# Layer-1 output mix rewritten as a paired scan, with the vector engine's second-layer work reordered to match

A Trainium2 kernel in raw Bass, reviewed for correctness before it was run.

## The reference

~~~python
import numpy as np
import jax
import jax.numpy as jnp
def _softmax(x, axis=-1):
    return jax.nn.softmax(x, axis=axis)
def _gelu(x):
    return jax.nn.gelu(x, approximate=True)
def _silu(x):
    return jax.nn.silu(x)
def _sigmoid(x):
    return jax.nn.sigmoid(x)
def _layernorm(x, axis=-1, eps=1e-05):
    m = jnp.mean(x, axis=axis, keepdims=True)
    v = jnp.var(x, axis=axis, keepdims=True)
    return (x - m) / jnp.sqrt(v + eps)
def _scatter_add(tgt, idx, src, axis=0):
    return tgt.at[idx].add(src)
def _segment_sum(src, seg, n):
    return jax.ops.segment_sum(src, seg, n)
kernel_name = 'mk_cond_resid_d2_seqx_r4_062244'
def setup_inputs(seed: int=0):
    np.random.seed(seed)
    _w = jnp.asarray
    def _rec_inputs():
        import jax
        import jax.numpy as jnp
        _rk = jax.random.key(seed)
        x = -0.000125 + 0.9999 * jax.random.normal(jax.random.fold_in(_rk, 1), (8, 512, 256), jnp.float32)
        _lenS = 512 - jax.random.randint(jax.random.fold_in(_rk, 7), (8,), 0, max(1, 512 // 4) + 1, jnp.int32)
        _lenS2 = 512 - jax.random.randint(jax.random.fold_in(_rk, 8), (8,), 0, max(1, 512 // 4) + 1, jnp.int32)
        cond_1024 = -0.00493535 + 1.00056 * jax.random.normal(jax.random.fold_in(_rk, 11), (8, 256), jnp.float32)
        return (x, cond_1024)
    x, cond_1024 = _rec_inputs()
    def _L0_cond_setup():
        import jax, jax.numpy as jnp
        import numpy as np
        import math
        D = 256
        H = 256
        key = jax.random.key(seed)
        k1, k2, k3, k4 = jax.random.split(key, 4)
        x = jax.random.normal(k1, (64, 128, D), dtype=jnp.float32)
        h0 = jax.random.normal(k2, (64, H), dtype=jnp.float32)
        Wx = jax.random.normal(k3, (D, 4 * H), dtype=jnp.float32) / math.sqrt(D)
        Wh = jax.random.normal(k4, (H, 4 * H), dtype=jnp.float32) / math.sqrt(H)
        b = jnp.zeros((4 * H,), dtype=jnp.float32)
        return {'x': x, 'h0': h0, 'Wx': Wx, 'Wh': Wh, 'b': b}
    _L0_cond_all = _L0_cond_setup()
    _L0_cond_in = {k: v for k, v in _L0_cond_all.items() if k in ('Wx', 'Wh', 'b')}
    del _L0_cond_all
    def _L1_cond_setup():
        import jax, jax.numpy as jnp
        import numpy as np
        INPUT_DIM = 256
        LATENT_DIM = 256
        key = jax.random.key(seed)
        ks = jax.random.split(key, 8)
        B, T = (64, 128)
        concat_dim = INPUT_DIM + LATENT_DIM
        s = lambda fan_in: 1.0 / np.sqrt(fan_in)
        return {'x': jax.random.normal(ks[0], (B, T, INPUT_DIM), dtype=jnp.float32), 'h0': jax.random.normal(ks[1], (B, LATENT_DIM), dtype=jnp.float32), 'w_W': jax.random.uniform(ks[2], (concat_dim, 2 * LATENT_DIM), jnp.float32, -s(concat_dim), s(concat_dim)), 'w_b': jax.random.uniform(ks[3], (2 * LATENT_DIM,), jnp.float32, -s(concat_dim), s(concat_dim)), 'wx_W': jax.random.uniform(ks[4], (INPUT_DIM, LATENT_DIM), jnp.float32, -s(INPUT_DIM), s(INPUT_DIM)), 'wx_b': jax.random.uniform(ks[5], (LATENT_DIM,), jnp.float32, -s(INPUT_DIM), s(INPUT_DIM)), 'wh_W': jax.random.uniform(ks[6], (LATENT_DIM, LATENT_DIM), jnp.float32, -s(LATENT_DIM), s(LATENT_DIM)), 'wh_b': jax.random.uniform(ks[7], (LATENT_DIM,), jnp.float32, -s(LATENT_DIM), s(LATENT_DIM))}
    _L1_cond_all = _L1_cond_setup()
    _L1_cond_in = {k: v for k, v in _L1_cond_all.items() if k in ('w_W', 'w_b', 'wx_W', 'wx_b', 'wh_W', 'wh_b')}
    del _L1_cond_all
    return {'x': x, 'cond_1024': cond_1024, 'L0_cond_Wx': _L0_cond_in['Wx'], 'L0_cond_Wh': _L0_cond_in['Wh'], 'L0_cond_b': _L0_cond_in['b'], 'L1_cond_w_W': _L1_cond_in['w_W'], 'L1_cond_w_b': _L1_cond_in['w_b'], 'L1_cond_wx_W': _L1_cond_in['wx_W'], 'L1_cond_wx_b': _L1_cond_in['wx_b'], 'L1_cond_wh_W': _L1_cond_in['wh_W'], 'L1_cond_wh_b': _L1_cond_in['wh_b']}
def reference(x, cond_1024, L0_cond_Wx, L0_cond_Wh, L0_cond_b, L1_cond_w_W, L1_cond_w_b, L1_cond_wx_W, L1_cond_wx_b, L1_cond_wh_W, L1_cond_wh_b):
    import jax
    import jax.numpy as jnp
    def _L0_cond_ref(x, h0, Wx, Wh, b):
        import jax, jax.numpy as jnp
        import numpy as np
        import math
        D = 256
        H = 256
        Hdim = h0.shape[1]
        xW = jnp.einsum('ntd,dk->ntk', x, Wx) + b
        c0 = jnp.zeros_like(h0)
        def step(carry, xw_t):
            prev_h, prev_c = carry
            a = xw_t + prev_h @ Wh
            i = jax.nn.sigmoid(a[:, :Hdim])
            f = jax.nn.sigmoid(a[:, Hdim:2 * Hdim])
            o = jax.nn.sigmoid(a[:, 2 * Hdim:3 * Hdim])
            g = jnp.tanh(a[:, 3 * Hdim:])
            next_c = f * prev_c + i * g
            next_h = o * jnp.tanh(next_c)
            return ((next_h, next_c), next_h)
        xW_t = jnp.swapaxes(xW, 0, 1)
        _, hs = jax.lax.scan(step, (h0, c0), xW_t)
        hn = jnp.swapaxes(hs, 0, 1)
        return hn
    def _L1_cond_ref(x, h0, w_W, w_b, wx_W, wx_b, wh_W, wh_b):
        import jax, jax.numpy as jnp
        import numpy as np
        INPUT_DIM = 256
        LATENT_DIM = 256
        xT = jnp.swapaxes(x, 0, 1)
        def step(h, x_t):
            fused = jax.nn.sigmoid(jnp.concatenate([x_t, h], axis=-1) @ w_W + w_b)
            hidden_state, output_state = jnp.split(fused, 2, axis=-1)
            memory_state = x_t @ wx_W + wx_b + hidden_state * (h @ wh_W + wh_b)
            h_new = output_state * h + (1.0 - output_state) * jnp.tanh(memory_state)
            return (h_new, h_new)
        _, hs = jax.lax.scan(step, h0, xT)
        return jnp.swapaxes(hs, 0, 1)
    x = x + _L0_cond_ref(x, cond_1024, L0_cond_Wx, L0_cond_Wh, L0_cond_b)
    x = x + _L1_cond_ref(x, cond_1024, L1_cond_w_W, L1_cond_w_b, L1_cond_wx_W, L1_cond_wx_b, L1_cond_wh_W, L1_cond_wh_b)
    return x
_drawn_inputs = setup_inputs
def setup_inputs(seed=0):
    import zlib
    import numpy as np
    out = dict(_drawn_inputs(seed))
    spreads = {'L0_cond_b': (0.0, 0.1)}
    factors = {'L1_cond_w_b': 8.0, 'L1_cond_wh_b': 3.902}
    for name, (base, spread) in spreads.items():
        noise = np.random.default_rng([zlib.crc32(name.encode()), seed]).standard_normal(out[name].shape)
        drawn = base * np.exp(spread * noise) if base else spread * noise
        out[name] = jnp.asarray(drawn.astype(out[name].dtype))
    for name, factor in factors.items():
        out[name] = (out[name] * factor).astype(out[name].dtype)
    return out
~~~

## The kernel before

This version passed the check below.

~~~python
import concourse.bass as bass
from concourse import mybir
from contextlib import ExitStack
def recurrent_layers(nc, x, state0, wx0, wh0, wx1, wh1, biases, out):
    F32 = mybir.dt.float32
    F16 = mybir.dt.float16
    ALU = mybir.AluOpType
    ACT = mybir.ActivationFunctionType
    AX = mybir.AxisListType
    P = 128
    STEPS = 512
    B = 8
    K = 2
    S = K * B
    PART = 2
    SP = K * PART * B
    CH = 4
    CHUNK = CH * S
    BODY = 2 * CH
    LAG = BODY
    M0, M1 = 8, 6
    G, I, F, O = [6, 7], [0, 1], [2, 3], [4, 5]
    HID, OUT, CAND, MEM = [0, 1], [2, 3], [4, 5], [4, 5]
    VS = 64.0
    WS = 64.0
    ACC = VS * WS
    ctx = ExitStack()
    with ctx:
        def sb(name, shape, dt=F32):
            return ctx.enter_context(nc.sbuf_tensor(name, shape, dt))
        def sem(name):
            return ctx.enter_context(nc.semaphore(name))
        xs = sb("xs", [P, STEPS * S])
        stage = sb("stage", [P, 2 * K * (M0 + M1) * P])
        WCOLS = {"wx0": M0 * P, "wh0": M0 * P, "wx1": M1 * P, "wh1": M1 * P}
        wparts = {n: sb(n + "_parts", [P, PART, K, c], F16) for n, c in WCOLS.items()}
        NB, LOW = M0 + M1 + K, 32
        bias = sb("bias", [2 * LOW, P])
        bias_rows = sb("bias_rows", [2 * LOW, P], F16)
        full = sb("full", [2 * LOW, NB, CH, B], F16)
        chosen = sb("chosen", [2 * LOW, NB, CH, B], F16)
        cond = sb("cond", [P, S])
        x_parts = sb("x_parts", [P, 2, CH, K, PART, B], F16)
        x1_parts = sb("x1_parts", [P, 2, CH, K, PART, B], F16)
        h0_parts = sb("h0_parts", [P, K, PART, B], F16)
        h1_parts = sb("h1_parts", [P, K, PART, B], F16)
        h0_all = sb("h0_all", [P, BODY, S])
        h1_all = sb("h1_all", [P, BODY, S])
        z_g = sb("z_g", [P, S])
        z_i = sb("z_i", [P, S])
        z_f = sb("z_f", [P, S])
        z_o = sb("z_o", [P, S])
        g_new = sb("g_new", [P, S])
        i_gate = sb("i_gate", [P, S])
        o_gate = sb("o_gate", [P, S])
        cell_pairs = [sb(f"cell_pairs{i}", [P, 2 * S + 2]) for i in range(2)]
        f_pairs = sb("f_pairs", [P, 2 * S])
        t_cell = sb("t_cell", [P, S])
        z_hid = sb("z_hid", [P, S])
        z_out = sb("z_out", [P, S])
        mem_pairs = sb("mem_pairs", [P, 2, CH, S, 2])
        hid_pairs = sb("hid_pairs", [P, 2 * S])
        mem = sb("mem", [P, 2 * S])
        u_gate = sb("u_gate", [P, S])
        keep = sb("keep", [P, S])
        fresh = sb("fresh", [P, S])
        t_mem = sb("t_mem", [P, S])
        new = sb("new", [P, S])
        def bank(name):
            return ctx.enter_context(nc.psum_tensor(name, [P, 512], F32))
        WIDTH = CH * PART * B
        b_i = [bank(f"b_i_out_mem{i}") for i in range(2)]
        b_f = [bank(f"b_f_cand{i}") for i in range(2)]
        b_g = [bank(f"b_g_hid{i}") for i in range(2)]
        b_o = [bank(f"b_o{i}") for i in range(2)]
        BANKS = [(b_i, 3 * K), (b_f, 2 * K), (b_g, 2 * K), (b_o, K)]
        def cols(banks, first, tiles):
            return [t[:, first * WIDTH:(first + tiles) * WIDTH]
                    .rearrange("p (t m q b) -> p t m q b", t=CH, m=tiles, q=PART) for t in banks]
        s_i, s_out, s_mem = cols(b_i, 0, K), cols(b_i, K, K), cols(b_i, 2 * K, K)
        s_f, s_cand = cols(b_f, 0, K), cols(b_f, K, K)
        s_g, s_hid = cols(b_g, 0, K), cols(b_g, K, K)
        s_o = cols(b_o, 0, K)
        dma_x0, dma_x, dma_small = sem("dma_x0"), sem("dma_x"), sem("dma_small")
        dma_w = {n: sem("dma_" + n) for n in WCOLS}
        out_stored = sem("out_stored")
        rows_zero, full_set, chosen_ready = sem("rows_zero"), sem("full_set"), sem("chosen_ready")
        hi_ready, lo_ready = sem("hi_ready"), sem("lo_ready")
        factors_zero = sem("factors_zero")
        bias_split, bias_ready = sem("bias_split"), sem("bias_ready")
        state_hi, state_ready = sem("state_hi"), sem("state_ready")
        h0_ready, h0_whole = sem("h0_ready"), sem("h0_whole")
        g_summed, i_summed, f_summed, o_summed = sem("g_summed"), sem("i_summed"), sem("f_summed"), sem("o_summed")
        z_g_ready, z_i_ready, z_f_ready, z_o_ready = sem("z_g_ready"), sem("z_i_ready"), sem("z_f_ready"), sem("z_o_ready")
        gi_ready, cell_tanh = sem("gi_ready"), sem("cell_tanh")
        cell_terms, cell_ready = sem("cell_terms"), sem("cell_ready")
        h1_ready, h1_whole = sem("h1_ready"), sem("h1_whole")
        hid_summed, cand_summed, out_summed = sem("hid_summed"), sem("cand_summed"), sem("out_summed")
        z_hid_ready, z_out_ready = sem("z_hid_ready"), sem("z_out_ready")
        mem_terms = sem("mem_terms")
        out_gate_ready, mem_tanh = sem("out_gate_ready"), sem("mem_tanh")
        mem_ready, new_ready = sem("mem_ready"), sem("new_ready")
        x_hi, x_split, x_used = sem("x_hi"), sem("x_split"), sem("x_used")
        x1_ready, x1_hi, x1_split, x1_used = sem("x1_ready"), sem("x1_hi"), sem("x1_split"), sem("x1_used")
        mem_summed, xm_ready, out_ready = sem("mem_summed"), sem("xm_ready"), sem("out_ready")
        STAGE_AT, at = {}, 0
        for n, c in WCOLS.items():
            STAGE_AT[n] = at
            at += K * c
        def staged(n):
            return stage[:, STAGE_AT[n]:STAGE_AT[n] + K * WCOLS[n]].rearrange("p (k c) -> p k c", k=K)
        SPLITS = [("wx0", 0, 4 * K * P), ("wh0", 0, 4 * K * P), ("wx1", 0, 3 * K * P), ("wh1", 0, 3 * K * P)]
        DONE = {n: 1 + max(i for i, s in enumerate(SPLITS) if s[0] == n) for n in WCOLS}
        FIRST = 16
        block = ctx.enter_context(nc.Block())
        LOOP_FROM, LOOP_TO = 2 * BODY, STEPS - BODY
        def slots(eng, slot, twice=False):
            for t in range(LOOP_FROM):
                slot(0, 0, t)
            with eng.Fori(LOOP_FROM // BODY, LOOP_TO // BODY, 1) as turn:
                base, base_c = eng.snap(turn * BODY), eng.snap(turn * (BODY // CH))
                more = [eng.snap(turn * (2 * BODY))] if twice else []
                for t in range(BODY):
                    slot(base, base_c, t, *more)
            for t in range(LOOP_TO, STEPS + LAG + 1):
                slot(0, 0, t)
        def when(base, t):
            return None if not isinstance(base, int) else t
        def chunk_of(c0, c):
            return xs[:, bass.ds(c0 * CHUNK + c * CHUNK, CHUNK)]
        def pair(t, par, q):
            return t[:, par].rearrange("p t k q b -> p q (t k) b")[:, q]
        def odd(t):
            return t[:, :].rearrange("p (s two) -> p s two", two=2)[:, :, 1]
        def cell_of(t):
            return cell_pairs[t % 2][:, 1:1 + 2 * S].rearrange("p (s two) -> p s two", two=2)[:, :, 0]
        @block.sync
        def _(sp):
            def rows(a, lo, hi):
                return a[:, lo:hi]
            sp.dma_start(staged("wx0"), wx0).then_inc(dma_w["wx0"], 16)
            sp.dma_start(xs[:, 0:FIRST * S], rows(x, 0, FIRST * S)).then_inc(dma_x0, 16)
            sp.dma_start(staged("wh0"), wh0).then_inc(dma_w["wh0"], 16)
            sp.dma_start(staged("wx1"), wx1).then_inc(dma_w["wx1"], 16)
            sp.dma_start(staged("wh1"), wh1).then_inc(dma_w["wh1"], 16)
            sp.dma_start(xs[:, FIRST * S:], rows(x, FIRST * S, STEPS * S)).then_inc(dma_x, 16)
            W = BODY * S
            with sp.Fori(0, STEPS // BODY, 1) as n:
                sp.wait_ge(out_ready, n * 2 + 2)
                sp.dma_start(out[:, bass.ds(n * W, W)], xs[:, bass.ds(n * W, W)]).then_inc(out_stored, 16)
            sp.wait_ge(out_stored, 16 * (STEPS // BODY))
        @block.gpsimd
        def _(pool):
            pool.dma_start(cond[:, :], state0).then_inc(dma_small, 16)
            for at in (0, LOW):
                pool.dma_start(bias[at:at + NB, :], biases).then_inc(dma_small, 16)
            pool.memset(bias_rows[:, :], 0.0).then_inc(rows_zero, 1)
            pool.memset(f_pairs[:, :], 0.0)
            pool.memset(hid_pairs[:, :], 0.0).then_inc(factors_zero, 1)
            pool.memset(full[:, :, :, :], VS).then_inc(full_set, 1)
            pool.wait_ge(full_set, 1)
            for at in (0, LOW):
                pool.affine_select(out=chosen[at:at + LOW], in_=full[at:at + LOW], compare_op=ALU.is_equal, fill=0.0,
                                   base=0, pattern=[[-1, NB], [0, CH], [0, B]], channel_multiplier=1).then_inc(chosen_ready, 1)
        @block.scalar
        def _(act):
            def x_high(c, b4):
                act.activation(pair(x_parts, c % 2, 0), chunk_of(b4, c).rearrange("p (a b) -> p a b", b=B),
                               ACT.Copy, scale=VS).then_inc(x_hi, 1)
            act.wait_ge(dma_x0, 16)
            for c in range(2):
                x_high(c, 0)
            for n, lo, hi in SPLITS:
                act.wait_ge(dma_w[n], 16)
                act.activation(wparts[n][:, 0, :, lo:hi], staged(n)[:, :, lo:hi], ACT.Copy, scale=WS).then_inc(hi_ready, 1)
            act.wait_ge(factors_zero, 1)
            def tanh(out_, in_, scale=1 / ACC):
                return act.activation(out_, in_, ACT.Tanh, scale=scale)
            def sigmoid(out_, in_, scale=1 / ACC):
                return act.activation(out_, in_, ACT.Sigmoid, scale=scale)
            def slot(base, b4, t):
                n = when(base, t)
                u = t - LAG
                c, tt = t // CH, t % CH
                l0 = n is None or n < STEPS
                l1 = n is None or LAG <= n < STEPS + LAG
                if l0:
                    act.wait_ge(z_g_ready, base + t + 1)
                    tanh(g_new[:, :], z_g[:, :])
                    act.wait_ge(z_i_ready, base + t + 1)
                    sigmoid(i_gate[:, :], z_i[:, :]).then_inc(gi_ready, 1)
                    act.wait_ge(z_f_ready, base + t + 1)
                    sigmoid(odd(f_pairs), z_f[:, :]).then_inc(cell_terms, 1)
                    act.wait_ge(z_o_ready, base + t + 1)
                    sigmoid(o_gate[:, :], z_o[:, :])
                    act.wait_ge(cell_ready, base + t + 1)
                    tanh(t_cell[:, :], cell_of(t + 1), 1.0).then_inc(cell_tanh, 1)
                if l1:
                    act.wait_ge(z_hid_ready, base + u + 1)
                    sigmoid(odd(hid_pairs), z_hid[:, :]).then_inc(mem_terms, 1)
                if l1:
                    act.wait_ge(z_out_ready, base + u + 1)
                    sigmoid(u_gate[:, :], z_out[:, :]).then_inc(out_gate_ready, 1)
                    sigmoid(fresh[:, :], z_out[:, :], -1 / ACC)
                    act.wait_ge(mem_ready, base + u + 1)
                    tanh(t_mem[:, :], odd(mem)).then_inc(mem_tanh, 1)
                if tt == 1 and (n is None or c + 2 < STEPS // CH):
                    act.wait_ge(x_used, b4 + c + 1)
                    x_high(c + 2, b4)
                if tt == 0 and (n is None or 1 <= c <= STEPS // CH):
                    if n is None or c > 2:
                        act.wait_ge(x1_used, b4 + c - 2)
                    act.wait_ge(x1_ready, b4 + c)
                    act.activation(pair(x1_parts, (c - 1) % 2, 0), chunk_of(b4, c - 1).rearrange("p (a b) -> p a b", b=B),
                                   ACT.Copy, scale=VS).then_inc(x1_hi, 1)
            slots(act, slot)
        @block.vector
        def _(dve):
            V = nc.vector
            def parts(t, q):
                return t.rearrange("p k q b -> p q k b")[:, q]
            def add_parts(z, sums, done):
                V.tensor_reduce(z.rearrange("p (m b) -> p m b", b=B), sums.rearrange("p m q b -> p m b q"),
                                AX.X, ALU.add).then_inc(done, 1)
            def heads(t):
                return t.rearrange("p (k b) -> p k b", k=K)
            def pairs_of(t):
                return cell_pairs[t % 2][:, 1:1 + 2 * S].rearrange("p (s two) -> p s two", two=2)
            def steps_of(t, c):
                first = (c % 2) * CH
                return t[:, first:first + CH, :].rearrange("p t s -> p (t s)")
            dve.wait_ge(dma_small, 48)
            for pairs in cell_pairs:
                V.memset(pairs[:, :], 0.0)
            c3 = heads(cond[:, :])
            V.tensor_scalar_mul(parts(h0_parts, 0), c3, VS)
            V.tensor_scalar_mul(parts(h1_parts, 0), c3, VS)
            V.tensor_scalar_mul(h1_all[:, (LAG - 1) % BODY, :], cond[:, :], VS).then_inc(state_hi, 1)
            dve.wait_ge(rows_zero, 1)
            V.tensor_scalar_mul(bias_rows[0:NB, :], bias[0:NB, :], WS)
            V.tensor_scalar_mul(bias_rows[LOW:LOW + NB, :], bias[LOW:LOW + NB, :], WS).then_inc(bias_split, 1)
            dve.wait_ge(state_hi, 1)
            for h in (h0_parts, h1_parts):
                V.scalar_tensor_tensor(out=parts(h, 1), in0=c3, scalar=VS, in1=parts(h, 0),
                                       op0=ALU.mult, op1=ALU.subtract).then_inc(state_ready, 1)
            dve.wait_ge(bias_split, 1)
            V.scalar_tensor_tensor(out=bias_rows[LOW:LOW + NB, :], in0=bias[LOW:LOW + NB, :], scalar=WS,
                                   in1=bias_rows[LOW:LOW + NB, :], op0=ALU.mult, op1=ALU.subtract).then_inc(bias_ready, 1)
            def low(i):
                n, lo, hi = SPLITS[i]
                dve.wait_ge(hi_ready, i + 1)
                for k in range(K):
                    ins = V.scalar_tensor_tensor(out=wparts[n][:, 1, k, lo:hi], in0=staged(n)[:, k, lo:hi], scalar=WS,
                                                 in1=wparts[n][:, 0, k, lo:hi], op0=ALU.mult, op1=ALU.subtract)
                ins.then_inc(lo_ready, 1)
            def x_low(c, b4):
                dve.wait_ge(x_hi, b4 + c + 1)
                V.scalar_tensor_tensor(out=pair(x_parts, c % 2, 1),
                                       in0=chunk_of(b4, c).rearrange("p (a b) -> p a b", b=B), scalar=VS,
                                       in1=pair(x_parts, c % 2, 0), op0=ALU.mult, op1=ALU.subtract).then_inc(x_split, 1)
            dve.wait_ge(dma_x0, 16)
            for c in range(2):
                x_low(c, 0)
            for i in range(len(SPLITS)):
                low(i)
            dve.wait_ge(dma_x, 16)
            def slot(base, b4, t, base2=0):
                n = when(base, t)
                u = t - LAG
                i0, i1 = t % BODY, (t - 1) % BODY
                c, tt = t // CH, t % CH
                l0 = n is None or n < STEPS
                l1 = n is None or LAG <= n < STEPS + LAG
                l1_before = n is None or LAG < n <= STEPS + LAG
                more_x = n is None or c + 2 < STEPS // CH
                have_x1 = n is None or 1 <= c <= STEPS // CH
                g0, g1 = c % 2, (c - LAG // CH) % 2
                if l1_before:
                    dve.wait_ge(mem_tanh, base + u)
                    V.scalar_tensor_tensor(out=new[:, :], in0=fresh[:, :], scalar=VS, in1=t_mem[:, :],
                                           op0=ALU.mult, op1=ALU.mult).then_inc(new_ready, 1)
                    dve.wait_ge(new_ready, base + u)
                    V.tensor_tensor(parts(h1_parts, 0), heads(new[:, :]), heads(keep[:, :]), ALU.add)
                    V.tensor_tensor(h1_all[:, i1, :], new[:, :], keep[:, :], ALU.add).then_inc(h1_whole, 1)
                if l0:
                    dve.wait_ge(g_summed, base + t + 1)
                    add_parts(z_g[:, :], s_g[g0][:, tt], z_g_ready)
                    dve.wait_ge(i_summed, base + t + 1)
                    add_parts(z_i[:, :], s_i[g0][:, tt], z_i_ready)
                if l1_before:
                    dve.wait_ge(h1_whole, base + u)
                    V.tensor_tensor(parts(h1_parts, 1), heads(h1_all[:, i1, :]), parts(h1_parts, 0),
                                    ALU.subtract).then_inc(h1_ready, 1)
                if l0:
                    dve.wait_ge(f_summed, base + t + 1)
                    add_parts(z_f[:, :], s_f[g0][:, tt], z_f_ready)
                here = chunk_of(b4, c - 1) if have_x1 else None
                if tt == 0 and have_x1:
                    V.tensor_tensor(here, steps_of(h0_all, c - 1), here, ALU.add).then_inc(x1_ready, 1)
                if tt == 1 and have_x1:
                    dve.wait_ge(x1_hi, b4 + c)
                    V.scalar_tensor_tensor(out=pair(x1_parts, (c - 1) % 2, 1), in0=here.rearrange("p (a b) -> p a b", b=B),
                                           scalar=VS, in1=pair(x1_parts, (c - 1) % 2, 0), op0=ALU.mult,
                                           op1=ALU.subtract).then_inc(x1_split, 1)
                if tt == 2 and more_x:
                    x_low(c + 2, b4)
                if (tt == 3 and (n is None or 3 <= c)) or (n is not None and n == STEPS + LAG):
                    result = chunk_of(b4, c - 3)
                    V.scalar_tensor_tensor(out=result, in0=steps_of(h1_all, c - 3), scalar=1 / VS, in1=result,
                                           op0=ALU.mult, op1=ALU.add).then_inc(out_ready, 1)
                if l0:
                    dve.wait_ge(gi_ready, base + t + 1)
                    V.tensor_tensor(pairs_of(t)[:, :, 1], i_gate[:, :], g_new[:, :], ALU.mult).then_inc(cell_terms, 1)
                    dve.wait_ge(o_summed, base + t + 1)
                    add_parts(z_o[:, :], s_o[g0][:, tt], z_o_ready)
                    dve.wait_ge(cell_terms, base2 + 2 * t + 2)
                    V.tensor_tensor_scan(out=cell_pairs[(t + 1) % 2][:, 0:2 * S], data0=f_pairs[:, :],
                                         data1=cell_pairs[t % 2][:, 1:1 + 2 * S], initial=0.0,
                                         op0=ALU.mult, op1=ALU.add).then_inc(cell_ready, 1)
                if l1:
                    dve.wait_ge(hid_summed, base + u + 1)
                    add_parts(z_hid[:, :], s_hid[g1][:, tt], z_hid_ready)
                    dve.wait_ge(cand_summed, base + u + 1)
                    V.tensor_reduce(mem_pairs[:, g1, tt, :, 0].rearrange("p (m b) -> p m b", b=B),
                                    s_cand[g1][:, tt].rearrange("p m q b -> p m b q"), AX.X, ALU.add).then_inc(mem_terms, 1)
                if l0:
                    dve.wait_ge(cell_tanh, base + t + 1)
                    V.scalar_tensor_tensor(out=parts(h0_parts, 0), in0=heads(o_gate[:, :]), scalar=VS,
                                           in1=heads(t_cell[:, :]), op0=ALU.mult, op1=ALU.mult)
                    V.tensor_tensor(h0_all[:, i0, :], o_gate[:, :], t_cell[:, :], ALU.mult).then_inc(h0_whole, 1)
                if l1:
                    dve.wait_ge(out_summed, base + u + 1)
                    add_parts(z_out[:, :], s_out[g1][:, tt], z_out_ready)
                if l0:
                    dve.wait_ge(h0_whole, base + t + 1)
                    V.scalar_tensor_tensor(out=parts(h0_parts, 1), in0=heads(h0_all[:, i0, :]), scalar=VS,
                                           in1=parts(h0_parts, 0), op0=ALU.mult, op1=ALU.subtract).then_inc(h0_ready, 1)
                if l1:
                    dve.wait_ge(mem_terms, base2 + 2 * u + 2)
                    V.tensor_tensor_scan(out=mem[:, :], data0=hid_pairs[:, :],
                                         data1=mem_pairs[:, g1, tt].rearrange("p s two -> p (s two)"), initial=0.0,
                                         op0=ALU.mult, op1=ALU.add).then_inc(mem_ready, 1)
                    dve.wait_ge(out_gate_ready, base + u + 1)
                    V.tensor_tensor(keep[:, :], u_gate[:, :], h1_all[:, i1, :], ALU.mult)
                if tt == 2 and have_x1:
                    dve.wait_ge(mem_summed, b4 + c)
                    V.tensor_reduce(mem_pairs[:, (c - 1) % 2, :, :, 1].rearrange("p t (m b) -> p (t m) b", b=B),
                                    s_mem[(c - 1) % 2].rearrange("p t m q b -> p (t m) b q"), AX.X, ALU.add).then_inc(xm_ready, 1)
            slots(dve, slot, twice=True)
        @block.tensor
        def _(pe):
            def mm(o, w, rhs, start=False):
                return nc.tensor.matmul(o, w, rhs, start=start, stop=True, skip_group_check=True)
            def tile(n, q, k, m):
                return wparts[n][:, q, k, m * P:(m + 1) * P]
            def biases_in(par):
                row = 0
                for banks, tiles in BANKS:
                    for first in range(0, tiles, K):
                        o = banks[par][:, first * WIDTH:(first + K) * WIDTH] \
                            .rearrange("p (t m q b) -> p m t q b", t=CH, m=K, q=PART)[:, :, :, 0]
                        mm(o, bias_rows[:, :], chosen[:, row:row + K], first == 0)
                        row += K
            def first_layer(par):
                return [(s[par], j, m) for s, ms in ((s_g, G), (s_i, I), (s_f, F), (s_o, O)) for j, m in enumerate(ms)]
            def second_layer(par):
                return [(s[par], j, m) for s, ms in ((s_mem, MEM), (s_hid, HID), (s_out, OUT)) for j, m in enumerate(ms)]
            PER = PART * K
            def inputs(rows, matrix, values, lo, hi):
                for n in range(lo, hi):
                    sums, j, m = rows[n // PER]
                    q, k = n % PER // K, n % K
                    ins = mm(sums[:, :, j].rearrange("p t q b -> p t (q b)"), tile(matrix, q, k, m),
                             values[:, :, k].rearrange("p t q b -> p t (q b)"))
                return ins
            def recurrent(sums, tiles, matrix, h):
                for j, m in enumerate(tiles):
                    for q in range(PART):
                        for k in range(K):
                            ins = mm(sums[:, j].rearrange("p q b -> p (q b)"), tile(matrix, q, k, m),
                                     h[:, k].rearrange("p q b -> p (q b)"))
                return ins
            pe.wait_ge(chosen_ready, 2)
            pe.wait_ge(bias_ready, 1)
            biases_in(0)
            pe.wait_ge(hi_ready, DONE["wx0"])
            pe.wait_ge(lo_ready, DONE["wx0"])
            pe.wait_ge(x_split, 1)
            inputs(first_layer(0), "wx0", x_parts[:, 0], 0, M0 * PER).then_inc(x_used, 1)
            pe.wait_ge(hi_ready, len(SPLITS))
            pe.wait_ge(lo_ready, len(SPLITS))
            pe.wait_ge(state_ready, 2)
            def slot(base, b4, t):
                n = when(base, t)
                u = t - LAG
                c, tt = t // CH, t % CH
                g0, g1 = c % 2, (c - LAG // CH) % 2
                other = (c + 1) % 2
                more = n is None or c + 1 < STEPS // CH
                have_x1 = n is None or 1 <= c <= STEPS // CH
                SHARE = (M0 + M1) * PER // CH
                EARLY = 3
                def x_products(lo, hi):
                    return inputs(first_layer(other), "wx0", x_parts[:, other], lo, hi)
                def x1_products(lo, hi):
                    return inputs(second_layer(other), "wx1", x1_parts[:, other], lo, hi)
                if n is None or n < STEPS:
                    if n != 0:
                        pe.wait_ge(h0_ready, base + t)
                    recurrent(s_g[g0][:, tt], G, "wh0", h0_parts).then_inc(g_summed, 1)
                    recurrent(s_i[g0][:, tt], I, "wh0", h0_parts).then_inc(i_summed, 1)
                    recurrent(s_f[g0][:, tt], F, "wh0", h0_parts).then_inc(f_summed, 1)
                    recurrent(s_o[g0][:, tt], O, "wh0", h0_parts).then_inc(o_summed, 1)
                if tt == 0 and more:
                    pe.wait_ge(x_split, b4 + c + 2)
                    biases_in(other)
                if tt == 1 and more:
                    x_products(SHARE - 4, SHARE - 1)
                if tt == 2 and more:
                    x_products(M0 * PER - 4, M0 * PER).then_inc(x_used, 1)
                if tt == 3 and have_x1:
                    x1_products(2 * PER + 2, 2 * PER + 4)
                if n is None or LAG <= n < STEPS + LAG:
                    if n != LAG:
                        pe.wait_ge(h1_ready, base + u)
                    else:
                        pe.wait_ge(z_g_ready, base + t + 1)
                    recurrent(s_hid[g1][:, tt], HID, "wh1", h1_parts).then_inc(hid_summed, 1)
                    if n is None or n < STEPS:
                        pe.wait_ge(z_f_ready, base + t + 1)
                    recurrent(s_cand[g1][:, tt], CAND, "wh1", h1_parts).then_inc(cand_summed, 1)
                    recurrent(s_out[g1][:, tt], OUT, "wh1", h1_parts).then_inc(out_summed, 1)
                if tt == 0 and more:
                    x_products(0, SHARE - 4)
                elif tt == 0 and have_x1:
                    biases_in(other)
                if tt == 1 and more:
                    x_products(SHARE - 1, M0 * PER - 4)
                if tt == 2 and have_x1:
                    pe.wait_ge(x1_split, b4 + c)
                    x1_products(0, 2 * PER).then_inc(mem_summed, 1)
                    x1_products(2 * PER, 2 * PER + 2)
                if tt == 3 and have_x1:
                    x1_products(2 * PER + 4, 4 * PER)
                    pe.wait_ge(xm_ready, b4 + c)
                    x1_products(4 * PER, M1 * PER).then_inc(x1_used, 1)
            slots(pe, slot)
def kernel(x, cond_1024, L0_cond_Wx, L0_cond_Wh, L0_cond_b, L1_cond_w_W, L1_cond_w_b,
           L1_cond_wx_W, L1_cond_wx_b, L1_cond_wh_W, L1_cond_wh_b):
    import numpy as np
    import concourse.bacc as bacc
    from concourse import mybir as _mybir
    from concourse.bass_utils import run_bass_kernel_spmd
    n, steps, d = x.shape
    p, k = 128, d // 128
    def matrix(w):
        w = np.asarray(w)
        return np.ascontiguousarray(w.reshape(k, p, -1).transpose(1, 0, 2))
    cut = np.asarray
    b0, b_w = cut(L0_cond_b), cut(L1_cond_w_b)
    w_W = np.asarray(L1_cond_w_W)
    arrays = {
        "x": np.ascontiguousarray(np.asarray(x).reshape(n, steps, k, p).transpose(3, 1, 2, 0)).reshape(p, -1),
        "state0": np.ascontiguousarray(np.asarray(cond_1024).reshape(n, k, p).transpose(2, 1, 0)).reshape(p, -1),
        "wx0": matrix(L0_cond_Wx), "wh0": matrix(L0_cond_Wh),
        "wx1": matrix(np.concatenate([w_W[:d], np.asarray(L1_cond_wx_W)], axis=1)),
        "wh1": matrix(np.concatenate([w_W[d:], np.asarray(L1_cond_wh_W)], axis=1)),
        "biases": np.concatenate([cut(v).reshape(-1, p) for v in (
            b0[0:d], b_w[d:], L1_cond_wx_b, b0[d:2 * d], L1_cond_wh_b, b0[3 * d:], b_w[:d], b0[2 * d:3 * d])]),
    }
    nc = bacc.Bacc("TRN2", target_bir_lowering=False, num_devices=1)
    args = [nc.dram_tensor(name, a.shape, _mybir.dt.float32, kind="ExternalInput").ap() for name, a in arrays.items()]
    out = nc.dram_tensor("out", [p, steps * k * n], _mybir.dt.float32, kind="ExternalOutput").ap()
    recurrent_layers(nc, *args, out)
    r = run_bass_kernel_spmd(nc, [arrays], core_ids=[0])
    got = np.asarray(r.results[0]["out"]).reshape(p, steps, k, n)
    return np.ascontiguousarray(got.transpose(3, 1, 2, 0)).reshape(n, steps, d)
~~~

## The change

The second layer's blend `out*h + (1-out)*tanh(mem)` is rewritten as `t + out*(h - t)` and computed by one `tensor_tensor_scan` over interleaved pairs, as the cell and memory updates already are. This removes the second sigmoid (`fresh`) and the `keep`, `new` and `u_gate` buffers. `h1_all` holds the unscaled state in the odd half of each pair. The memory scan moves ahead of the low half of `h0`, so that the tanh of the memory starts sooner, and the output-gate sum follows later because it is needed only for the final blend.

~~~diff
--- before.py
+++ after.py
@@ -44,9 +44,9 @@
         x1_parts = sb("x1_parts", [P, 2, CH, K, PART, B], F16)
         h0_parts = sb("h0_parts", [P, K, PART, B], F16)
         h1_parts = sb("h1_parts", [P, K, PART, B], F16)
         h0_all = sb("h0_all", [P, BODY, S])
-        h1_all = sb("h1_all", [P, BODY, S])
+        h1_all = sb("h1_all", [P, BODY, S, 2])
         z_g = sb("z_g", [P, S])
         z_i = sb("z_i", [P, S])
         z_f = sb("z_f", [P, S])
         z_o = sb("z_o", [P, S])
@@ -60,13 +60,10 @@
         z_out = sb("z_out", [P, S])
         mem_pairs = sb("mem_pairs", [P, 2, CH, S, 2])
         hid_pairs = sb("hid_pairs", [P, 2 * S])
         mem = sb("mem", [P, 2 * S])
-        u_gate = sb("u_gate", [P, S])
-        keep = sb("keep", [P, S])
-        fresh = sb("fresh", [P, S])
-        t_mem = sb("t_mem", [P, S])
-        new = sb("new", [P, S])
+        out_pairs = sb("out_pairs", [P, 2 * S])
+        mix_pairs = sb("mix_pairs", [P, 2 * S])
         def bank(name):
             return ctx.enter_context(nc.psum_tensor(name, [P, 512], F32))
         WIDTH = CH * PART * B
         b_i = [bank(f"b_i_out_mem{i}") for i in range(2)]
@@ -93,14 +90,15 @@
         g_summed, i_summed, f_summed, o_summed = sem("g_summed"), sem("i_summed"), sem("f_summed"), sem("o_summed")
         z_g_ready, z_i_ready, z_f_ready, z_o_ready = sem("z_g_ready"), sem("z_i_ready"), sem("z_f_ready"), sem("z_o_ready")
         gi_ready, cell_tanh = sem("gi_ready"), sem("cell_tanh")
         cell_terms, cell_ready = sem("cell_terms"), sem("cell_ready")
-        h1_ready, h1_whole = sem("h1_ready"), sem("h1_whole")
+        h1_ready, h1_whole, h1_high = sem("h1_ready"), sem("h1_whole"), sem("h1_high")
         hid_summed, cand_summed, out_summed = sem("hid_summed"), sem("cand_summed"), sem("out_summed")
         z_hid_ready, z_out_ready = sem("z_hid_ready"), sem("z_out_ready")
         mem_terms = sem("mem_terms")
-        out_gate_ready, mem_tanh = sem("out_gate_ready"), sem("mem_tanh")
-        mem_ready, new_ready = sem("mem_ready"), sem("new_ready")
+        mem_tanh = sem("mem_tanh")
+        mix_terms = sem("mix_terms")
+        mem_ready = sem("mem_ready")
         x_hi, x_split, x_used = sem("x_hi"), sem("x_split"), sem("x_used")
         x1_ready, x1_hi, x1_split, x1_used = sem("x1_ready"), sem("x1_hi"), sem("x1_split"), sem("x1_used")
         mem_summed, xm_ready, out_ready = sem("mem_summed"), sem("xm_ready"), sem("out_ready")
         STAGE_AT, at = {}, 0
@@ -131,8 +129,10 @@
         def pair(t, par, q):
             return t[:, par].rearrange("p t k q b -> p q (t k) b")[:, q]
         def odd(t):
             return t[:, :].rearrange("p (s two) -> p s two", two=2)[:, :, 1]
+        def even(t):
+            return t[:, :].rearrange("p (s two) -> p s two", two=2)[:, :, 0]
         def cell_of(t):
             return cell_pairs[t % 2][:, 1:1 + 2 * S].rearrange("p (s two) -> p s two", two=2)[:, :, 0]
         @block.sync
         def _(sp):
@@ -155,8 +155,9 @@
             for at in (0, LOW):
                 pool.dma_start(bias[at:at + NB, :], biases).then_inc(dma_small, 16)
             pool.memset(bias_rows[:, :], 0.0).then_inc(rows_zero, 1)
             pool.memset(f_pairs[:, :], 0.0)
+            pool.memset(out_pairs[:, :], 0.0)
             pool.memset(hid_pairs[:, :], 0.0).then_inc(factors_zero, 1)
             pool.memset(full[:, :, :, :], VS).then_inc(full_set, 1)
             pool.wait_ge(full_set, 1)
             for at in (0, LOW):
@@ -175,10 +176,10 @@
                 act.activation(wparts[n][:, 0, :, lo:hi], staged(n)[:, :, lo:hi], ACT.Copy, scale=WS).then_inc(hi_ready, 1)
             act.wait_ge(factors_zero, 1)
             def tanh(out_, in_, scale=1 / ACC):
                 return act.activation(out_, in_, ACT.Tanh, scale=scale)
-            def sigmoid(out_, in_, scale=1 / ACC):
-                return act.activation(out_, in_, ACT.Sigmoid, scale=scale)
+            def sigmoid(out_, in_):
+                return act.activation(out_, in_, ACT.Sigmoid, scale=1 / ACC)
             def slot(base, b4, t):
                 n = when(base, t)
                 u = t - LAG
                 c, tt = t // CH, t % CH
@@ -198,13 +199,12 @@
                 if l1:
                     act.wait_ge(z_hid_ready, base + u + 1)
                     sigmoid(odd(hid_pairs), z_hid[:, :]).then_inc(mem_terms, 1)
                 if l1:
+                    act.wait_ge(mem_ready, base + u + 1)
+                    tanh(odd(mix_pairs), odd(mem)).then_inc(mem_tanh, 1)
                     act.wait_ge(z_out_ready, base + u + 1)
-                    sigmoid(u_gate[:, :], z_out[:, :]).then_inc(out_gate_ready, 1)
-                    sigmoid(fresh[:, :], z_out[:, :], -1 / ACC)
-                    act.wait_ge(mem_ready, base + u + 1)
-                    tanh(t_mem[:, :], odd(mem)).then_inc(mem_tanh, 1)
+                    sigmoid(odd(out_pairs), z_out[:, :]).then_inc(mix_terms, 1)
                 if tt == 1 and (n is None or c + 2 < STEPS // CH):
                     act.wait_ge(x_used, b4 + c + 1)
                     x_high(c + 2, b4)
                 if tt == 0 and (n is None or 1 <= c <= STEPS // CH):
@@ -234,9 +234,9 @@
                 V.memset(pairs[:, :], 0.0)
             c3 = heads(cond[:, :])
             V.tensor_scalar_mul(parts(h0_parts, 0), c3, VS)
             V.tensor_scalar_mul(parts(h1_parts, 0), c3, VS)
-            V.tensor_scalar_mul(h1_all[:, (LAG - 1) % BODY, :], cond[:, :], VS).then_inc(state_hi, 1)
+            V.tensor_copy(h1_all[:, (LAG - 1) % BODY, :, 1], cond[:, :]).then_inc(state_hi, 1)
             dve.wait_ge(rows_zero, 1)
             V.tensor_scalar_mul(bias_rows[0:NB, :], bias[0:NB, :], WS)
             V.tensor_scalar_mul(bias_rows[LOW:LOW + NB, :], bias[LOW:LOW + NB, :], WS).then_inc(bias_split, 1)
             dve.wait_ge(state_hi, 1)
@@ -275,23 +275,24 @@
                 more_x = n is None or c + 2 < STEPS // CH
                 have_x1 = n is None or 1 <= c <= STEPS // CH
                 g0, g1 = c % 2, (c - LAG // CH) % 2
                 if l1_before:
-                    dve.wait_ge(mem_tanh, base + u)
-                    V.scalar_tensor_tensor(out=new[:, :], in0=fresh[:, :], scalar=VS, in1=t_mem[:, :],
-                                           op0=ALU.mult, op1=ALU.mult).then_inc(new_ready, 1)
-                    dve.wait_ge(new_ready, base + u)
-                    V.tensor_tensor(parts(h1_parts, 0), heads(new[:, :]), heads(keep[:, :]), ALU.add)
-                    V.tensor_tensor(h1_all[:, i1, :], new[:, :], keep[:, :], ALU.add).then_inc(h1_whole, 1)
+                    dve.wait_ge(mix_terms, base2 + 2 * u)
+                    V.tensor_tensor_scan(out=h1_all[:, i1].rearrange("p s two -> p (s two)"), data0=out_pairs[:, :],
+                                         data1=mix_pairs[:, :], initial=0.0, op0=ALU.mult, op1=ALU.add).then_inc(h1_whole, 1)
                 if l0:
                     dve.wait_ge(g_summed, base + t + 1)
                     add_parts(z_g[:, :], s_g[g0][:, tt], z_g_ready)
+                if l1_before:
+                    dve.wait_ge(h1_whole, base + u)
+                    V.tensor_scalar_mul(parts(h1_parts, 0), heads(h1_all[:, i1, :, 1]), VS).then_inc(h1_high, 1)
+                if l0:
                     dve.wait_ge(i_summed, base + t + 1)
                     add_parts(z_i[:, :], s_i[g0][:, tt], z_i_ready)
                 if l1_before:
-                    dve.wait_ge(h1_whole, base + u)
-                    V.tensor_tensor(parts(h1_parts, 1), heads(h1_all[:, i1, :]), parts(h1_parts, 0),
-                                    ALU.subtract).then_inc(h1_ready, 1)
+                    dve.wait_ge(h1_high, base + u)
+                    V.scalar_tensor_tensor(out=parts(h1_parts, 1), in0=heads(h1_all[:, i1, :, 1]), scalar=VS,
+                                           in1=parts(h1_parts, 0), op0=ALU.mult, op1=ALU.subtract).then_inc(h1_ready, 1)
                 if l0:
                     dve.wait_ge(f_summed, base + t + 1)
                     add_parts(z_f[:, :], s_f[g0][:, tt], z_f_ready)
                 here = chunk_of(b4, c - 1) if have_x1 else None
@@ -305,10 +306,11 @@
                 if tt == 2 and more_x:
                     x_low(c + 2, b4)
                 if (tt == 3 and (n is None or 3 <= c)) or (n is not None and n == STEPS + LAG):
                     result = chunk_of(b4, c - 3)
-                    V.scalar_tensor_tensor(out=result, in0=steps_of(h1_all, c - 3), scalar=1 / VS, in1=result,
-                                           op0=ALU.mult, op1=ALU.add).then_inc(out_ready, 1)
+                    first = (c - 3) % 2 * CH
+                    V.tensor_tensor(result, h1_all[:, first:first + CH, :, 1].rearrange("p t s -> p (t s)"), result,
+                                    ALU.add).then_inc(out_ready, 1)
                 if l0:
                     dve.wait_ge(gi_ready, base + t + 1)
                     V.tensor_tensor(pairs_of(t)[:, :, 1], i_gate[:, :], g_new[:, :], ALU.mult).then_inc(cell_terms, 1)
                     dve.wait_ge(o_summed, base + t + 1)
@@ -328,21 +330,21 @@
                     V.scalar_tensor_tensor(out=parts(h0_parts, 0), in0=heads(o_gate[:, :]), scalar=VS,
                                            in1=heads(t_cell[:, :]), op0=ALU.mult, op1=ALU.mult)
                     V.tensor_tensor(h0_all[:, i0, :], o_gate[:, :], t_cell[:, :], ALU.mult).then_inc(h0_whole, 1)
                 if l1:
-                    dve.wait_ge(out_summed, base + u + 1)
-                    add_parts(z_out[:, :], s_out[g1][:, tt], z_out_ready)
+                    dve.wait_ge(mem_terms, base2 + 2 * u + 2)
+                    V.tensor_tensor_scan(out=mem[:, :], data0=hid_pairs[:, :],
+                                         data1=mem_pairs[:, g1, tt].rearrange("p s two -> p (s two)"), initial=0.0,
+                                         op0=ALU.mult, op1=ALU.add).then_inc(mem_ready, 1)
                 if l0:
                     dve.wait_ge(h0_whole, base + t + 1)
                     V.scalar_tensor_tensor(out=parts(h0_parts, 1), in0=heads(h0_all[:, i0, :]), scalar=VS,
                                            in1=parts(h0_parts, 0), op0=ALU.mult, op1=ALU.subtract).then_inc(h0_ready, 1)
                 if l1:
-                    dve.wait_ge(mem_terms, base2 + 2 * u + 2)
-                    V.tensor_tensor_scan(out=mem[:, :], data0=hid_pairs[:, :],
-                                         data1=mem_pairs[:, g1, tt].rearrange("p s two -> p (s two)"), initial=0.0,
-                                         op0=ALU.mult, op1=ALU.add).then_inc(mem_ready, 1)
-                    dve.wait_ge(out_gate_ready, base + u + 1)
-                    V.tensor_tensor(keep[:, :], u_gate[:, :], h1_all[:, i1, :], ALU.mult)
+                    dve.wait_ge(out_summed, base + u + 1)
+                    add_parts(z_out[:, :], s_out[g1][:, tt], z_out_ready)
+                    dve.wait_ge(mem_tanh, base + u + 1)
+                    V.tensor_tensor(even(mix_pairs), h1_all[:, i1, :, 1], odd(mix_pairs), ALU.subtract).then_inc(mix_terms, 1)
                 if tt == 2 and have_x1:
                     dve.wait_ge(mem_summed, b4 + c)
                     V.tensor_reduce(mem_pairs[:, (c - 1) % 2, :, :, 1].rearrange("p t (m b) -> p (t m) b", b=B),
                                     s_mem[(c - 1) % 2].rearrange("p t m q b -> p (t m) b q"), AX.X, ALU.add).then_inc(xm_ready, 1)
~~~

## The check

The check is the build for the chip, then a run in the instruction-level simulator with its race detector on. The run must end, and the outputs must be finite and agree with the reference within bounds. The ways it can end:

A. it passes
B. a data race: two accesses to the same memory (SBUF, PSUM or DRAM) that nothing orders, a PSUM bank conflict among them
C. a semaphore race: a wait that different increments can meet, or an increment or clear that is not ordered with a wait and can change what the wait sees
D. deadlock or hang: instructions wait on each other for ever, whether the build finds the cycle, the simulator stops, or the run times out
E. NaN or inf turns up in an output or on the way
F. wrong values: finite, but they differ from the reference by more than the check allows
G. a read of memory that was never written or still holds another tile's data, or an access out of bounds
H. the build refuses the kernel: no space, an operand or instruction that the hardware rules do not allow, or a check of the builder such as low-precision accumulation
I. the chip stops the program with an error

## The review, before the run

**PSUM bank `b_i` (least trust).** `cols` puts `s_i`, `s_out` and `s_mem` in the same bank, and `g0` equals `g1` because `LAG // CH` is 2. In slot t the DVE reads `s_out[g1][:, tt]` for `z_out`. The next PE writes to that bank come in slot t+1.

Before the change the DVE order was `z_out`, then the low half of `h0_parts` with `.then_inc(h0_ready, 1)`. The PE's `pe.wait_ge(h0_ready, base + t)` therefore also proved that the `z_out` read had ended. The new order is memory scan, `h0_ready`, then `dve.wait_ge(out_summed, base + u + 1)` and `add_parts(z_out...)`. The increment the PE waits for now precedes the read.

With numbers:
- In slot 8, u = 0 and c = 2. The DVE raises `h0_ready` to 9, then reads `b_i[0]`.
- In slot 9 the PE passes `h0_ready >= 9`, issues 8 matmuls for `s_g`, then `recurrent(s_i[g0][:, tt], I, ...)` into `b_i[0]`.
- No wait lies between. The PE's next proof that `z_out` is finished is `h1_ready` of slot 9, which comes after all four first-layer groups.

The Trainium skill's PSUM page says a TensorE write and a VectorE access to one bank and quadrant collide even at different columns.

The overlap is also byte for byte at a chunk edge. In slot 11 the DVE reads `s_out[0][:, 3]`. In slot 12, c = 3 and `other` = 0, so `biases_in(other)` rewrites the `s_out` columns of `b_i[0]`. Its `x_split >= 5` wait was already met by `x_low(4)` in slot 10. Only 32 matmuls separate the two in time, and no semaphore orders them.

**Other bank reuse is still ordered.**
- `z_g` and `z_i` precede `h1_ready`, which guards `s_hid` and `s_out`; slot 8 has the explicit `z_g_ready` wait.
- `s_cand` waits for `z_f_ready`.
- `z_o`, `z_hid` and the candidate reduce still precede `h0_ready`.
- `s_mem` is guarded by `xm_ready`.

**`mix_pairs`.** ACT writes the odd half after `mem_ready`. The DVE writes the even half after `mem_tanh >= u+1`. The scan waits for `mix_terms >= 2u`. Overwriting is safe because the DVE waited for `h1_whole` before the next memory scan.

**`out_pairs`.** The Pool memset precedes `factors_zero`, and ACT waits for that. The odd half is rewritten only after the next `z_out_ready`, which follows the `h1_whole` wait.

**`z_out`, `z_hid`, `mem`.** Each is rewritten only after a DVE wait on the ACT instruction that read it: `mix_terms`, `mem_terms` and `mem_tanh` respectively.

**`mix_terms` counts.** There is one increment from ACT and one from the DVE per step. ACT's increment for step u needs `z_out_ready >= u+1`, which the DVE raises only after passing the wait for 2u. No early increment can stand in for a missing one. `base2` is 16 per turn, which matches 2 × 8 steps.

**`h1_all`.** Step u lives at index u % 8. The start state goes to index 7, which `i1` names in slot 8. Even halves are never read except as scan output, and a scan writes them anyway. The chunk read at `tt == 3` comes five slots or more before reuse. Slot 520 reads index 7 after the `h1_whole` wait. `out_ready` still totals 128.

**`h1_parts`.** High and low halves are ordered by `h1_high`. PE reads of the old value ended before `out_summed`, which the DVE waited for in the previous slot.

**Deadlock.** ACT's `mem_tanh` needs only `mem_ready`. The DVE raises `z_out_ready` before waiting for `mem_tanh`. PE waits are unchanged. No cycle appears.

**Shapes, space, numerics.** The strided merge `p t s -> p (t s)` has steps 32 and 2 with 16 elements, so it is regular. SBUF grows by 448 bytes per partition. `t + out*(h - t)` is well conditioned in fp32, and the scale `VS` moves correctly into the two halves.

Chances: A 6%, B 86%, C 2%, D 1%, E 1%, F 2%, G 1%, H 1%, I 0%.

Forecast: B

## The result

The version failed with a data race.

~~~text
PsumBankConflict: PSUM bank conflict (core 0): PE WRITE(b_i_out_mem0) and the earlier DVE READ(b_i_out_mem0) both use PSUM bank 0, partitions 0-31, and nothing orders them: the earlier instruction is DVE instruction #111 and engine PE is only synchronized with DVE instructions through #110. Two engines may not access one 2048-byte PSUM bank within the same 32-partition quadrant at the same time, reads included and whether or not their bytes overlap (here partitions 0-127 on DVE and 0-127 on PE): the bank is one single-ported RAM per partition and the hardware does not arbitrate. On trn2 the NEFF runs to completion and NRT reports TRAINIUM_NC_ERROR_TYPE_PSUM_COLLISION (NRT_EXEC_COMPLETED_WITH_ERR, code 1004), a colliding read can return corrupted data and a colliding Activation or DVE write is mostly dropped; measured for every pairing of a PE write, an Activation read or write and a DVE read or write in one block, clean across quadrants and across banks. Order the two with a semaphore wait, or put them on different banks. (neuron-cc's scheduler fences such pairs, in a pass concourse does not run; Tile serializes the accesses to each PSUM bank.)
Prior Instruction I-928 : DVE TensorReduce wait:S[out_summed]>=1 out=[dt.float32@z_out_set:[[16, 128], [1, 16]]] in=[dt.float32@b_i_out_mem0_set+128:[[512, 128], [16, 2], [1, 8], [8, 2]]] op=AluOpType.add axis=AxisListType.X  update:S[z_out_ready]++1
Current Instruction I-2501 :  PE Matmult out=[dt.float32@b_i_out_mem0_set+32:[[512, 128], [1, 16]]] in=[dt.float16@h0_parts_set:[[32, 128], [1, 16]], dt.float16@wh0_parts_set:[[4096, 128], [1, 128]]] start_tensor_calc=False stop_tensor_calc=True tile_size=(128, 128) tile_position=(0, 0) 
~~~

## The repair

A later version passed the same check. Against the failing version:

~~~diff
--- before.py
+++ after.py
@@ -66,18 +66,18 @@
         def bank(name):
             return ctx.enter_context(nc.psum_tensor(name, [P, 512], F32))
         WIDTH = CH * PART * B
-        b_i = [bank(f"b_i_out_mem{i}") for i in range(2)]
+        b_i = [bank(f"b_i_mem{i}") for i in range(2)]
         b_f = [bank(f"b_f_cand{i}") for i in range(2)]
         b_g = [bank(f"b_g_hid{i}") for i in range(2)]
-        b_o = [bank(f"b_o{i}") for i in range(2)]
-        BANKS = [(b_i, 3 * K), (b_f, 2 * K), (b_g, 2 * K), (b_o, K)]
+        b_o = [bank(f"b_o_out{i}") for i in range(2)]
+        BANKS = [b_i, b_f, b_g, b_o]
         def cols(banks, first, tiles):
             return [t[:, first * WIDTH:(first + tiles) * WIDTH]
                     .rearrange("p (t m q b) -> p t m q b", t=CH, m=tiles, q=PART) for t in banks]
-        s_i, s_out, s_mem = cols(b_i, 0, K), cols(b_i, K, K), cols(b_i, 2 * K, K)
+        s_i, s_mem = cols(b_i, 0, K), cols(b_i, K, K)
         s_f, s_cand = cols(b_f, 0, K), cols(b_f, K, K)
         s_g, s_hid = cols(b_g, 0, K), cols(b_g, K, K)
-        s_o = cols(b_o, 0, K)
+        s_o, s_out = cols(b_o, 0, K), cols(b_o, K, K)
         dma_x0, dma_x, dma_small = sem("dma_x0"), sem("dma_x"), sem("dma_small")
         dma_w = {n: sem("dma_" + n) for n in WCOLS}
         out_stored = sem("out_stored")
@@ -100,7 +100,7 @@
         mem_ready = sem("mem_ready")
         x_hi, x_split, x_used = sem("x_hi"), sem("x_split"), sem("x_used")
         x1_ready, x1_hi, x1_split, x1_used = sem("x1_ready"), sem("x1_hi"), sem("x1_split"), sem("x1_used")
-        mem_summed, xm_ready, out_ready = sem("mem_summed"), sem("xm_ready"), sem("out_ready")
+        mem_summed, out_ready = sem("mem_summed"), sem("out_ready")
         STAGE_AT, at = {}, 0
         for n, c in WCOLS.items():
             STAGE_AT[n] = at
@@ -347,7 +347,7 @@
                 if tt == 2 and have_x1:
                     dve.wait_ge(mem_summed, b4 + c)
                     V.tensor_reduce(mem_pairs[:, (c - 1) % 2, :, :, 1].rearrange("p t (m b) -> p (t m) b", b=B),
-                                    s_mem[(c - 1) % 2].rearrange("p t m q b -> p (t m) b q"), AX.X, ALU.add).then_inc(xm_ready, 1)
+                                    s_mem[(c - 1) % 2].rearrange("p t m q b -> p (t m) b q"), AX.X, ALU.add)
             slots(dve, slot, twice=True)
         @block.tensor
         def _(pe):
@@ -357,8 +357,8 @@
                 return wparts[n][:, q, k, m * P:(m + 1) * P]
             def biases_in(par):
                 row = 0
-                for banks, tiles in BANKS:
-                    for first in range(0, tiles, K):
+                for banks in BANKS:
+                    for first in (0, K):
                         o = banks[par][:, first * WIDTH:(first + K) * WIDTH] \
                             .rearrange("p (t m q b) -> p m t q b", t=CH, m=K, q=PART)[:, :, :, 0]
                         mm(o, bias_rows[:, :], chosen[:, row:row + K], first == 0)
@@ -412,6 +412,8 @@
                     recurrent(s_g[g0][:, tt], G, "wh0", h0_parts).then_inc(g_summed, 1)
                     recurrent(s_i[g0][:, tt], I, "wh0", h0_parts).then_inc(i_summed, 1)
                     recurrent(s_f[g0][:, tt], F, "wh0", h0_parts).then_inc(f_summed, 1)
+                    if n is None or n > LAG:
+                        pe.wait_ge(z_out_ready, base + u)
                     recurrent(s_o[g0][:, tt], O, "wh0", h0_parts).then_inc(o_summed, 1)
                 if tt == 0 and more:
                     pe.wait_ge(x_split, b4 + c + 2)
@@ -431,6 +433,8 @@
                     if n is None or n < STEPS:
                         pe.wait_ge(z_f_ready, base + t + 1)
                     recurrent(s_cand[g1][:, tt], CAND, "wh1", h1_parts).then_inc(cand_summed, 1)
+                    if n is None or n < STEPS:
+                        pe.wait_ge(z_o_ready, base + t + 1)
                     recurrent(s_out[g1][:, tt], OUT, "wh1", h1_parts).then_inc(out_summed, 1)
                 if tt == 0 and more:
                     x_products(0, SHARE - 4)
@@ -443,9 +447,7 @@
                     x1_products(0, 2 * PER).then_inc(mem_summed, 1)
                     x1_products(2 * PER, 2 * PER + 2)
                 if tt == 3 and have_x1:
-                    x1_products(2 * PER + 4, 4 * PER)
-                    pe.wait_ge(xm_ready, b4 + c)
-                    x1_products(4 * PER, M1 * PER).then_inc(x1_used, 1)
+                    x1_products(2 * PER + 4, M1 * PER).then_inc(x1_used, 1)
             slots(pe, slot)
 def kernel(x, cond_1024, L0_cond_Wx, L0_cond_Wh, L0_cond_b, L1_cond_w_W, L1_cond_w_b,
            L1_cond_wx_W, L1_cond_wx_b, L1_cond_wh_W, L1_cond_wh_b):
@@ -468,7 +470,7 @@
         "wx1": matrix(np.concatenate([w_W[:d], np.asarray(L1_cond_wx_W)], axis=1)),
         "wh1": matrix(np.concatenate([w_W[d:], np.asarray(L1_cond_wh_W)], axis=1)),
         "biases": np.concatenate([cut(v).reshape(-1, p) for v in (
-            b0[0:d], b_w[d:], L1_cond_wx_b, b0[d:2 * d], L1_cond_wh_b, b0[3 * d:], b_w[:d], b0[2 * d:3 * d])]),
+            b0[0:d], L1_cond_wx_b, b0[d:2 * d], L1_cond_wh_b, b0[3 * d:], b_w[:d], b0[2 * d:3 * d], b_w[d:])]),
     }
     nc = bacc.Bacc("TRN2", target_bir_lowering=False, num_devices=1)
     args = [nc.dram_tensor(name, a.shape, _mybir.dt.float32, kind="ExternalInput").ap() for name, a in arrays.items()]
~~~

## Which parts matter

Each of these was run through the same check:

- only the part of the repair at lines 350 to 350 (from `s_mem[(c - 1) % 2].rearrange("p t m q b -> p (t m) b q"), AX.X, ALU.ad`) of the failing version: deadlocked ("DeadlockException: Deadlock detected! / simulate(): machine quiescent with 64 timeline(s) still parked — deadlock: /   core 0 I-192: parked on SemWait { wait: SyncWait { sync_type: semaphore, id: 124, ant_name: Some("z_g_ready"), wait_mode: sem_ge_imm, wait_value: Some(9), wait_reg: None }, receive_overhead_ns: 8 }")
- only the part of the repair at lines 434 to 434 (from `recurrent(s_out[g1][:, tt], OUT, "wh1", h1_parts).then_inc(out_summed,`) of the failing version: failed with a data race, as before
- only the part of the repair at lines 446 to 471 (from `x1_products(2 * PER + 4, 4 * PER)`) of the failing version: failed with a data race, as before
- the repair without its part at lines 77 to 103 (from `s_i, s_out, s_mem = cols(b_i, 0, K), cols(b_i, K, K), cols(b_i, 2 * K,`) of the failing version: failed with a data race ("PsumBankConflict: PSUM bank conflict (core 0): PE WRITE(b_i_mem0) and the earlier DVE READ(b_i_mem0) both use PSUM bank 0, partitions 0-31, and nothing orders them: the earlier instruction is DVE instruction #88 and engine PE is only synchronized with DVE instructions through #87. Two engines may not access one 2048-byte PSUM bank within the same 32-partition quadrant at the same time, reads included and whether or not their bytes overlap (here partitions 0-127 on DVE and 0-127 on PE): the bank is one single-ported RAM per partition and the hardware does")
- the repair without its part at lines 434 to 434 (from `recurrent(s_out[g1][:, tt], OUT, "wh1", h1_parts).then_inc(out_summed,`) of the failing version: failed with a data race ("PsumBankConflict: PSUM bank conflict (core 0): PE WRITE(b_o_out0) and the earlier DVE READ(b_o_out0) both use PSUM bank 6, partitions 0-31, and nothing orders them: the earlier instruction is DVE instruction #103 and engine PE is only synchronized with DVE instructions through #100. Two engines may not access one 2048-byte PSUM bank within the same 32-partition quadrant at the same time, reads included and whether or not their bytes overlap (here partitions 0-127 on DVE and 0-127 on PE): the bank is one single-ported RAM per partition and the hardware do")

## Why

In the failing version the DVE's part of a slot has this order near its end: the memory scan, the low half of `h0_parts` with `.then_inc(h0_ready, 1)`, then `add_parts(z_out[:, :], s_out[g1][:, tt], z_out_ready)`. Before the change the `z_out` read stood ahead of the `h0_ready` increment. The PE's `pe.wait_ge(h0_ready, base + t)` therefore also ordered that read, and the reordering removed this.

`s_out` and `s_i` are column ranges of one bank, and `g0` equals `g1`. `WIDTH` is 4 * 2 * 8 = 64, so `s_out` starts at column 128. The message's read at `+128` waits for `out_summed` >= 1, so it is step u = 0, slot 8. Its write at `+32` is `s_i` with `tt` = 1: slot 9, first tile. By slot 9 the PE has waited for `h0_ready` >= 9 and issued eight `s_g` matmuls. Nothing in that path covers the later read.

Counting back from #111 in slot 8, the low half of `h0_parts` is #110. That matches "only synchronized with DVE instructions through #110".

The repair moves `s_out` into `b_o` beside `s_o`. It adds `pe.wait_ge(z_out_ready, base + u)` before the `s_o` group, which is now the first write to that bank in a slot. In slot 9 the wait is for 1, which the slot 8 read raises. The wait also stands before `biases_in(other)` at a chunk edge. This is a real order, not a silenced check. No run isolates this wait. By the code, without it `s_o` would meet the same unfinished read in the new bank (not run).

Sharing `b_o` creates a new pair, the `z_o` read and the `s_out` write of one slot. `pe.wait_ge(z_o_ready, base + t + 1)` orders them. The run without that line failed on `b_o_out0`, with DVE #103 against a PE synchronized through #100. Slot 8 counts as `z_g` #98, `z_i` #99, `z_f` #100, the `x1_ready` add #101, the i*g product #102 and `z_o` #103. That is the `z_o` read, with `z_f_ready` as the last order. The same line alone leaves the original race.

The run without lines 77 to 103 puts `s_out` back in `b_i` with the `xm_ready` wait gone. Slot 7 holds nine DVE instructions, #89 to #97, so #88 is the last of slot 6: the `s_mem[0]` reduce. The PE's slot 7 `x1_products` then writes `s_out[0]` into that bank. This run stops at a different pair, so it shows that dropping `xm_ready` depends on the bank move. It does not show what the new waits achieve without the move.

Removing the `xm_ready` wait adds no order, so it cannot cure the reported race. The part at lines 446 to 471 alone still ends in a data race; no pair is printed for it, and by the code the slot 7 pair above would come first. Removing only the increment deadlocks. The PE's `pe.wait_ge(xm_ready, b4 + c)`, for 1 in slot 7, stands before its slot 8 `s_g` group. The DVE's slot 8 `z_g` needs that group, and a waiter on `z_g_ready` >= 9 needs `z_g`. That run says nothing of the race.

The new order of `biases` and the changed `BANKS` only follow the columns' new places.

A smaller repair would keep the banks and the `xm_ready` wait and put `pe.wait_ge(z_out_ready, base + u)` before the `s_i` group for n > `LAG` (not run). Moving the `z_out` read back before `h0_ready` is another (not run). The evidence does not settle whether either passes.

## On a chip

It could do harm on a chip: the Trainium skill's PSUM page and the tool message both say that a TensorE write and a VectorE read in one bank and quadrant at the same time raise `PSUM_COLLISION` (status 1004) and can corrupt the read, even at different columns. Whether the two overlap in time here is not shown, since eight `s_g` matmuls stand between the `h0_ready` wait and the first `s_i` write.

## The review in hindsight

The review was right in letter and cause. The deciding step was to place the `z_out` read against the `h0_ready` increment in both versions: "The increment the PE waits for now precedes the read." It named the bank, slots 8 and 9 and the `s_i` group, and the message shows exactly that pair. Its chunk-edge pair, `biases_in(other)` over `s_out`, follows from the code, but the run stopped before it.

One safe line has wrong arithmetic: "The chunk read at `tt == 3` comes five slots or more before reuse." Chunk 0 is read in slot 15 (c = 3). Step 0 lies at index 0, and step 8 overwrites that index in slot 17, because step v is written in slot v + 9. The margin is two slots. The forecast did not rest on it: read and overwrite are both on the DVE with waits between them, and the repaired version, which keeps this DVE order, passed.

## What to carry to other kernels

When an instruction is moved past a semaphore increment on its own engine, list every wait on that semaphore and ask what each proved beyond its name. Here `h0_ready` had also covered the read of another quantity in a shared PSUM bank. Check PSUM by bank and quadrant, not by columns. When a range moves to another bank, redo the pairs for both banks: the run without the `z_o_ready` wait shows that a move can bring its own conflict.
